# A change to a kernel

A Trainium2 kernel in raw Bass. Each change is traced through the code before it is run; then its result is given, and at the end why.

## The inputs

From the reference program:

~~~python
kernel_name = 'mk_adaln_ffn_d4_seqx_r8_2e5187'
~~~

The reference program's inputs, by name, type and shape:

~~~text
x: float32 [64, 32, 512]
cond_128: float32 [64, 128]
fside_S_0: float32 [32]
L0_cond_weight: float32 [32, 8, 9]
L0_cond_c_weight: float32 [32, 128]
L0_ffn_base_W: float32 [512, 512]
L0_ffn_gate_W: float32 [28, 512]
L0_ffn_lora_A: float32 [28, 8, 512]
L0_ffn_lora_B: float32 [28, 512, 8]
L1_cond_W0: float32 [128, 128]
L1_cond_b0: float32 [128]
L1_cond_W1: float32 [128, 128]
L1_cond_b1: float32 [128]
L1_cond_W2: float32 [128, 8]
L1_cond_b2: float32 [8]
L1_cond_weight: float32 [8, 32, 32, 1]
L1_cond_bias_k: float32 [8, 32]
L1_ffn_w: float32 [512, 512]
L1_ffn_b: float32 [512]
L2_cond_W0: float32 [128, 128]
L2_cond_b0: float32 [128]
L2_cond_W1: float32 [128, 128]
L2_cond_b1: float32 [128]
L2_cond_W2: float32 [128, 8]
L2_cond_b2: float32 [8]
L2_cond_weight: float32 [8, 32, 32, 1]
L2_cond_bias_k: float32 [8, 32]
L2_ffn_W_gate: float16 [1792, 512]
L2_ffn_W_up: float16 [1792, 512]
L2_ffn_W_down: float16 [512, 1792]
L3_cond_W0: float32 [128, 128]
L3_cond_b0: float32 [128]
L3_cond_W1: float32 [128, 128]
L3_cond_b1: float32 [128]
L3_cond_W2: float32 [128, 8]
L3_cond_b2: float32 [8]
L3_cond_weight: float32 [8, 32, 32, 1]
L3_cond_bias_k: float32 [8, 32]
L3_ffn_gate_w: float32 [513, 3]
L3_ffn_gate_b: float32 [3]
L3_ffn_w1: float32 [3, 512, 512]
L3_ffn_b1: float32 [3, 512]
L3_ffn_w2: float32 [3, 512, 512]
L3_ffn_b2: float32 [3, 512]
~~~

## The kernel

This version passes the check below. Parts that the changes do not touch are left out, as marked.

~~~python
from contextlib import ExitStack
import concourse.bass as bass
from concourse import mybir
F32 = mybir.dt.float32
F32R = mybir.dt.float32r
I32 = mybir.dt.int32
BF16 = mybir.dt.bfloat16
U32 = mybir.dt.uint32
ALU = mybir.AluOpType
ACT = mybir.ActivationFunctionType
AX = mybir.AxisListType
P = 128
BATCH, CH, D = 64, 32, 512
BPT = P // CH
TILES = BATCH // BPT
GT = 4
GROUPS = TILES // GT
# ... lines 18 to 31 left out
AGW = CH * CH
AGB = AGW + CH
# ... lines 34 to 36 left out
MT = M2 // P
W2_CHUNKS = 7
E3 = 3
FT = D // P
VIS = int(CH * 0.3)
LAG2, HSLOTS = 2, 3
SLOTS, SINGLE, EARLY = BATCH // BPT, 14, 10
LAST = GROUPS - 1
W1_AT = MT * D
LL, RB, G, NG, I1, MISS, I2, DD, EE, ABS, GA, TMP = 0, 24, 36, 48, 60, 72, 84, 96, 104, 112, 116, 140
# ... lines 47 to 52 stand in the diff
        self.eng, self.sem, self.base, self.k = eng, sem, 0, 0
    def begin(self, base):
        self.base, self.k = base, 0
    def link(self, ins):
        self.k += 1
        ins.then_inc(self.sem, 1)
        self.eng.wait_ge(self.sem, self.base + self.k)
def parts(a, b):
    (ah, al), (bh, bl) = a, b
    return ((ah, bh), (ah, bl), (al, bh))
def flags(code):
    return code % 2, code // 2
def build(nc, x_rows, x_taps, cond_t, fside, cw_t, conv_w, l0_w, l0_ga, l0_lb,
          mlp_w01, mlp_w2, mlp_b01, mlp_b2, mix_w, l1_w, l1_b,
          wg, wu, wd, gate_w, gate_w_last, gate_b, w1, b1, w2, b2, out):
    with ExitStack() as ctx:
# ... lines 69 to 86 left out
        ag23 = sb("ag23", [P, 2 * TILES, CH], F32)
# ... lines 88 to 128 left out
        wgr = sb("wgr", [P, MT * D], F32R)
        wur = sb("wur", [P, MT * D], F32R)
# ... lines 131 to 137 left out
        with ExitStack() as st:
# ... lines 139 to 174 left out
            ag1 = sb("ag1", [P, TILES, CH], F32, st)
# ... lines 176 to 188 left out
        with ExitStack() as st:
            hth = sb("hth", [P, 2, D], F32R, st)
            htl = sb("htl", [P, 2, D], F32R, st)
            ob = sb("ob", [P, 2, D], F32, st)
# ... lines 193 to 198 left out
        xgt, xgb = (xc[:, 0], xc[:, 1], bdf[:].rearrange("p n o -> p (n o)")), raw3
# ... lines 200 to 221 left out
        bank = [ctx.enter_context(nc.psum_tensor(f"bank{i}", [P, 512], F32)) for i in range(8)]
# ... lines 223 to 232 left out
        s_m1, s_g1, s_at, s_att, s_atc, s_agc = (
            sem(f"s_{n}") for n in "m1 g1 at att atc agc".split())
# ... lines 235 to 237 left out
        (s_taph, s_tapl, s_cv, s_cvs, s_tt, s_t0h, s_t0l, s_ga, s_gd, s_ge, s_hm, s_ht, s_hth, s_htl, s_base, s_y0,
         s_x1, s_x1h, s_x1l, s_x1b, s_bdf, s_bdh, s_bdl, s_cd1, s_c1, s_qb, s_qt, s_qtc, s_y1, s_yt, s_x2) = (
            sem(f"s1_{n}") for n in ("taph tapl cv cvs tt t0h t0l ga gd ge hm ht hth htl base y0 "
# ... lines 241 to 249 left out
        s_gate, s_up, s_sil, s_hf, s_hh, s_hl, s_down = (sem(f"s2_{n}") for n in "gate up sil hf hh hl down".split())
# ... lines 251 to 253 left out
        (s_k, s_x3h, s_x3l, s_c3, s_te, s_lg, s_rsum, s_dd, s_ee, s_miss, s_gates, s_cls, s_clsd, s_ranks,
         s_hot, s_perm, s_idx) = (sem(f"r_{n}") for n in ("k x3h x3l c3 te lg rsum dd ee miss gates cls clsd ranks "
                                                         "hot perm idx").split())
        (s_xt, s_xth, s_xtl, s_pre, s_s1, s_f1, s_f2, s_hw, s_tr, s_hth3, s_htl3, s_dn, s_out) = (
            sem(f"s3_{n}") for n in "xt xth xtl pre s1 f1 f2 hw tr hth htl dn out".split())
        d_end, s_prod = sem("d3_end"), sem("s3_prod")
# ... lines 260 to 262 left out
        def _(sp):
# ... lines 264 to 293 left out
            def tables(l):
                sp.wait_ge(d_agg, 16 * (l + 1))
                mixed = aggd[l * BATCH:(l + 1) * BATCH, :].rearrange("(t b) n -> b t n", b=BPT)
                for b in range(BPT):
                    rows = slice(CH * b, CH * (b + 1))
                    dst = ag1[rows] if l == 0 else ag23[rows, (l - 1) * TILES:l * TILES]
                    sp.dma_start(dst, mixed[b, :, 0:AGW].rearrange("t (i o) -> i t o", i=CH)).then_inc(d_tab, 16)
                for b in range(BPT):
                    rows = slice(CH * b, CH * (b + 1))
                    sp.dma_start(bcol23[rows, (l - 1) * TILES:l * TILES] if l else bcol1[rows],
# ... lines 304 to 316 left out
            def load_bias():
                sp.dma_start(bias23[:].rearrange("p (b o) -> p b o", o=CH),
# ... lines 319 to 372 left out
            for s in range(GROUPS):
# ... lines 374 to 380 left out
                if s < LAST:
                    load_rest(s + 1)
            sp.wait_ge(s_down, LAST * MT + 11)
            sp.dma_start(b1c[:], b1.rearrange("e d -> (e d)").partition_broadcast(P)).then_inc(d_b1, 16)
            sp.wait_ge(s_down, GROUPS * MT)
            sp.dma_start(b2c[:], b2.rearrange("e d -> (e d)").partition_broadcast(P)).then_inc(d_b2, 16)
            store_xres(LAST)
            store_rows(LAST)
            sp.wait_ge(s_idx, 2)
# ... lines 390 to 400 stand in the diff
            nc.gpsimd.memset(mask4[:], 1.0).then_inc(s_const, 1)
            nc.gpsimd.memset(first[:], 0.0).then_inc(s_const, 1)
            nc.gpsimd.memset(ones[:], 1.0).then_inc(s_const, 1)
            nc.gpsimd.iota(iota[:], [[1, E0]], base=0, channel_multiplier=0,
                           allow_small_or_imprecise_dtypes=True).then_inc(s_const, 1)
            pool.wait_ge(s_const, 5)
            nc.gpsimd.affine_select(out=ident[:], in_=ident[:], compare_op=ALU.not_equal, fill=1.0, base=0,
                                    pattern=[[-1, P]], channel_multiplier=1).then_inc(s_const, 1)
            nc.gpsimd.affine_select(out=mask4[:], in_=mask4[:], compare_op=ALU.is_ge, fill=0.0, base=0,
                                    pattern=[[-CH, BPT]], channel_multiplier=1).then_inc(s_const, 1)
            nc.gpsimd.affine_select(out=first[:].rearrange("p (b c) -> p b c", c=CH),
                                    in_=first[:].rearrange("p (b c) -> p b c", c=CH), compare_op=ALU.not_equal,
                                    fill=1.0, base=0, pattern=[[-CH, BPT], [0, CH]], channel_multiplier=1).then_inc(s_const, 1)
            pool.wait_ge(s_const, 8)
            nc.gpsimd.affine_select(out=mask4[:], in_=mask4[:], compare_op=ALU.is_ge, fill=0.0, base=CH - 1,
                                    pattern=[[CH, BPT]], channel_multiplier=-1).then_inc(s_const, 1)
            pool.wait_ge(s_const, 9)
            def block_diag(dst, table):
                for n in range(dst.shape[1]):
                    ins = nc.gpsimd.tensor_tensor(
                        dst[:, n].rearrange("p (b o) -> p b o", b=BPT),
                        table[:, n:n + 1, :].to_broadcast([P, BPT, CH]),
                        mask4[:].unsqueeze(2).to_broadcast([P, BPT, CH]), ALU.mult)
# ... lines 424 to 454 left out
            def diag_full(at):
                block_diag(bdf[:], ag23[:, at:at + GT]).then_inc(s_gf, 1)
# ... lines 457 to 459 left out
            def x_lo(c, j):
                pool.wait_ge(s_xch, c * GT + j + 1)
                nc.gpsimd.tensor_tensor(xcl[:, j % 2], xc[:, j % 2], xch[:, j % 2].bitcast(F32), ALU.subtract).then_inc(s_xclp, 1)
# ... lines 463 to 467 left out
            def load_w2(q, matrices):
                cols = slice(q * W2_COLS, (q + 1) * W2_COLS)
                for dst, src in matrices:
                    pool.dma_start(dst[:, cols], src[:, cols]).then_inc(d_w2, 16)
            def step(t):
                x1_lo(t - 1)
                diag_lo(t - 1)
                if t + 2 < TILES:
                    tap_lo(t + 2)
                diag_tile(t)
                x1_bias(t - 1)
                if t == 8:
                    pool.wait_ge(d_tab, 16 * 5 * BPT)
# ... lines 481 to 489 stand in the diff
                    pool.wait_ge(s_w0l, KT)
                    pool.wait_ge(s_gas, 2)
# ... lines 492 to 497 stand in the diff
                pool.dma_start(mix3[r * MIX:(r + 1) * MIX].rearrange("k c l n -> k c (l n)"),
                               part.rearrange("q l n -> q (l n)")).then_inc(d_mst, 16)
            pool.wait_ge(d_mix, 16)
            nc.gpsimd.tensor_scalar(mixh[:], mixr[:], 1.0, 1.0, ALU.mult, ALU.mult).then_inc(s_mix, 1)
            pool.wait_ge(s_mix, 1)
            stack_rows(0, mixh[:])
            stack_rows(2, mixh[:])
            pool.wait_ge(s_mix, 2)
            stack_rows(1, mixl[:])
# ... lines 507 to 526 left out
            def split3(e):
                at = W1_AT + e * 8 * D
                for half in range(2):
                    done = 8 * e + 4 * half
                    if done:
                        pool.wait_ge(s_w3, done)
                    pool.dma_start(raw3[:], w1[:, e, 2 * half:2 * half + 2]).then_inc(d_raw, 16)
                    pool.wait_ge(d_raw, 16 * (2 * e + half + 1))
                    for k in range(2):
                        hi = slice(at + (2 * half + k) * D, at + (2 * half + k + 1) * D)
                        nc.gpsimd.tensor_scalar(wda[:, hi], raw3[:, k], 1.0, 1.0, ALU.mult, ALU.mult).then_inc(s_w3, 1)
                    for k in range(2):
                        hi = slice(at + (2 * half + k) * D, at + (2 * half + k + 1) * D)
                        lo = slice(hi.start + KT * D, hi.stop + KT * D)
                        pool.wait_ge(s_w3, done + k + 1)
# ... lines 542 to 544 left out
            def late_load(n):
                kind, k = LATE_W[n]
                src = w2[:, k // FT, k % FT] if kind == "w2" else w1[:, 2, k]
                pool.dma_start(raw3[:, n % 2], src).then_inc(d_late[n % 2], 16)
            def late_split(n):
                kind, k = LATE_W[n]
                if kind == "w2":
                    pool.wait_ge(s_up, LAST * MT + k + 1)
                    hi, lo = wgr[:, k * D:(k + 1) * D], wur[:, k * D:(k + 1) * D]
                else:
                    pool.wait_ge(s_down, LAST * MT + KT + k + 1)
# ... lines 556 to 563 left out
            def constants():
# ... lines 565 to 569 left out
                nc.gpsimd.iota(bval[:], [[0, P]], base=0, channel_multiplier=CH,
# ... lines 571 to 575 left out
                nc.gpsimd.iota(pio[:], [[-CH, BPT]], base=0, channel_multiplier=1,
                               allow_small_or_imprecise_dtypes=True).then_inc(s_k, 1)
                pool.wait_ge(s_k, 9)
                def blocks(m, op, base, step, channel):
                    view = m[:].rearrange("p (b c) -> p b c", c=CH)
                    return nc.gpsimd.affine_select(out=view, in_=view, compare_op=op, fill=0.0, base=base,
                                                   pattern=[[step, BPT], [0, CH]], channel_multiplier=channel).then_inc(s_k, 1)
                blocks(mvis, ALU.is_ge, 0, -CH, 1)
                blocks(mtxt, ALU.is_ge, -VIS, -CH, 1)
                nc.gpsimd.affine_select(out=selw[:, 60:64], in_=selw[:, 60:64], compare_op=ALU.not_equal, fill=1.0, base=0,
                                        pattern=[[-CH, BPT]], channel_multiplier=1).then_inc(s_k, 1)
# ... lines 587 to 589 left out
                blocks(mvis, ALU.is_ge, VIS - 1, CH, -1)
                blocks(mtxt, ALU.is_ge, CH - 1, CH, -1)
# ... lines 592 to 594 left out
            def ahead(c):
                diag_full(c * GT)
                diag_rest(2 * c - 1)
                x_lo(c, 0)
                x_lo(c, 1)
# ... lines 600 to 615 left out
            pool.wait_ge(s_cond, GROUPS * GT)
# ... lines 617 to 629 left out
            def table(rows, t):
                return rows[0:LAST * GTOK] if t < EARLY else rows[:]
            def row(t):
                return bass.IndirectOffsetOnAxis(ap=idx[:, t:t + 1], axis=0)
            def gather_t(t):
                pool.wait_ge(s_idx, 1 if t < EARLY else 2)
                pool.wait_ge(d_tsd, 16 * (LAST if t < EARLY else GROUPS))
                if t == 2:
                    pool.wait_ge(s_gl, 2 * GROUPS)
# ... lines 639 to 641 left out
            def gather_g(t):
                pool.wait_ge(d_gsd, 16 * (LAST if t < EARLY else GROUPS))
                if t >= 4:
                    pool.wait_ge(s_hw, FIRST_PASS[t - 3])
                nc.gpsimd.indirect_dma_start(xgg[:, t % 4], None, table(gsd, t), row(t)).then_inc(d_gg[t % 4], 16)
            def gather_b(t):
                pool.wait_ge(d_st, 16 * (LAST if t < EARLY else GROUPS))
                if t >= 2:
                    pool.wait_ge(s_out, t - 1)
                nc.gpsimd.indirect_dma_start(xgb[:, t % 2], None, table(xd2, t), row(t)).then_inc(d_gb[t % 2], 16)
            def bias_rows(t):
                pool.wait_ge(d_gb[t % 2], 16 * (t // 2 + 1))
                first_, end = BIAS_SUMS[t], BIAS_SUMS[t + 1]
                for n in range(first_, end):
# ... lines 656 to 658 left out
                    nc.gpsimd.tensor_tensor(xgb[:, t % 2], xgb[:, t % 2], prods[n - first_], ALU.add).then_inc(ch_xb, 1)
            def scatter(t):
                pool.wait_ge(s_out, t + 1)
                nc.gpsimd.indirect_dma_start(out.rearrange("t p d -> (t p) d"), row(t), ob[:, t % 2], None).then_inc(d_out[t % 2], 16)
# ... lines 663 to 675 left out
            for t in range(SLOTS - 1):
                scatter(t)
                if t + 2 < SLOTS:
                    gather_b(t + 2)
                if t + 4 < SLOTS and t + 4 != EARLY:
                    gather_t(t + 4)
                if t + 3 < SLOTS:
                    gather_g(t + 3)
                if t + 2 < SLOTS:
# ... lines 685 to 688 left out
        def _(act):
# ... lines 690 to 889 left out
            for s in range(GROUPS):
                c = s - 1
                for m in range(MT):
# ... lines 893 to 901 left out
                    if m >= HSLOTS:
                        act.wait_ge(s_down, s * MT + m - HSLOTS + 1)
# ... lines 904 to 925 left out
            def tokens_hi(t):
                act.wait_ge(s_xt, t + 1)
                if t >= 2:
                    act.wait_ge(s_pre, FIRST_PASS[t - 1])
                nc.scalar.activation(xch[:, t % 2], bank[3][:], ACT.Copy).then_inc(s_xth, 1)
            def hidden3_hi(p):
                act.wait_ge(s_tr, p + 1)
                if p >= 2:
                    act.wait_ge(s_dn, p - 1)
                nc.scalar.activation(hth[:, p % 2], bank[7 - p % 2][:], ACT.Copy).then_inc(s_hth3, 1)
            def functions(p):
                kind = PASSES[p][1]
                act.wait_ge(s_s1, p + 1)
                if p >= 2:
                    act.wait_ge(s_hw, p - 1)
                if kind != "1":
                    nc.scalar.activation(f1[:, p % 2], s1[:, p % 2], ACT.Tanh, scale=1.0 if kind in "A0" else 0.5).then_inc(s_f1, 1)
                if kind in "AB1":
                    nc.scalar.activation(f2[:, p % 2], s1[:, p % 2], ACT.Gelu).then_inc(s_f2, 1)
            def bias_products(t):
                if t == 0:
                    act.wait_ge(d_b2, 16)
                    act.wait_ge(s_gf, 2 * GROUPS)
                    act.wait_ge(s_tf, KT)
                act.wait_ge(d_gg[t % 4], 16 * (t // 4 + 1))
                if t < SINGLE:
                    act.wait_ge(s_idx, 1 if t < EARLY else 2)
                    lacks = flags(act.value_load(meta[0:1, t:t + 1], min_val=0, max_val=2))
                    rows_ = [b2c[:, bass.ds(lacks[0] * D, D)], b2c[:, bass.ds(2 * D - lacks[1] * D, D)]]
                    gates = (GF, GS)
                else:
                    rows_, gates = [b2c[:, e * D:(e + 1) * D] for e in range(E3)], (A0, G1, G2)
                if t:
                    act.wait_ge(ch_xb, BIAS_SUMS[t])
                for dst, src, g in zip(prods, rows_, gates):
                    nc.scalar.activation(dst, src, ACT.Copy, scale=xgg[:, t % 4, g:g + 1]).then_inc(s_prod, 1)
# ... lines 962 to 972 stand in the diff
                    bias_products(1)
                if p == FIRST_PASS[t] + 1 and t + 1 < SLOTS and t:
                    bias_products(t + 1)
                if p == 0:
                    x3_last_hi(0)
                if 2 <= p < 2 + GT:
                    rows_out(LAST, p - 2)
                if 2 <= p < 1 + GT:
                    x3_last_hi(p - 1)
                if p == 12:
                    route_exp(LAST)
            hidden3_hi(len(PASSES) - 1)
            act.wait_ge(s_idx, 2)
# ... lines 986 to 996 stand in the diff
            chain = Chain(dve, ch_set)
            v.memset(junk[:], 1.0).then_inc(s_junk, 1)
            dve.wait_ge(s_cvw, 1)
            v.tensor_tensor(cvl[:], conv_raw[:], cvh[:].bitcast(F32), ALU.subtract).then_inc(s_cvw, 1)
            dve.wait_ge(s_gas, 1)
            v.tensor_tensor(gal[:], ga_raw[:], gah[:].bitcast(F32), ALU.subtract).then_inc(s_gas, 1)
            def t0_lo(t):
                dve.wait_ge(s_t0h, t + 1)
                v.tensor_tensor(t0l[:].rearrange("p a n -> p (a n)"), p_tt[:], t0h[:].rearrange("p a n -> p (a n)").bitcast(F32),
# ... lines 1006 to 1009 left out
            def rows(n):
                return attm[:, n, :].unsqueeze(2).to_broadcast([BATCH, COND_LAYERS, MIX])
            def softmax_one():
# ... lines 1013 to 1017 left out
                v.tensor_tensor(att[:], att[:], rows(0), ALU.subtract).then_inc(s_at, 1)
            def softmax_two():
# ... lines 1020 to 1022 left out
                chain.link(v.tensor_tensor(att[:], atte[:], rows(2), ALU.mult))
# ... lines 1024 to 1087 left out
            def gated(t):
# ... lines 1089 to 1102 left out
                v.tensor_tensor(hm[:].rearrange("p (e r) -> p e r", r=RANK),
                                p_ga[:, 0:ER].rearrange("p (e r) -> p e r", r=RANK),
                                g0[:, 2].unsqueeze(2).to_broadcast([P, E0, RANK]), ALU.mult).then_inc(s_hm, 1)
# ... lines 1106 to 1152 left out
            def x_lo(c, tiles=(2, 3)):
                for j in tiles:
                    dve.wait_ge(s_xch, c * GT + j + 1)
                    v.tensor_tensor(xcl[:, j % 2], xc[:, j % 2], xch[:, j % 2].bitcast(F32), ALU.subtract).then_inc(s_xcld, 1)
# ... lines 1157 to 1159 left out
                def lo(kt):
                    dve.wait_ge(s_th, kt + 1)
                    v.tensor_tensor(tl[:, kt], tf[:, kt], th[:, kt].bitcast(F32), ALU.subtract).then_inc(s_tld, 1)
                for kt in range(KT):
                    v.tensor_tensor(tf[:, kt], p_pre[kt][:], bias23[:], ALU.add).then_inc(s_tf, 1)
                    if kt == 2:
                        lo(1)
                lo(3)
            def t_lo_p(c):
# ... lines 1169 to 1178 stand in the diff
            row_sum_0(TILES - 1)
            x_lo(0, (3,))
            t_rows()
            scaled_back(TILES - 2)
            quantised(TILES - 1)
            route = Chain(dve, ch_rt)
            blend = Chain(dve, ch_b)
            def col(n, w=GT):
                return rt[:, n:n + w]
# ... lines 1188 to 1202 left out
            def shares(c):
# ... lines 1204 to 1207 left out
                route.link(v.scalar_tensor_tensor(col(TMP + 16), ps[:, GT:2 * GT], 1.0 / ((CH - VIS) * D), col(TMP + 12),
# ... lines 1209 to 1214 left out
            def others(c):
# ... lines 1216 to 1232 left out
                for n, (x, y) in enumerate(((ab, ac), (nab, bc), (nac, nbc))):
                    v.tensor_tensor(col(I1 + GT * n), x, y, ALU.mult)
                for n, (x, y) in enumerate(((nab, nac), (ab, nbc), (ac, bc))):
# ... lines 1236 to 1273 left out
            def remaining():
                dve.wait_ge(s_clsd, GROUPS)
# ... lines 1276 to 1309 left out
            def indices(ph):
                ps = bank[2 if ph else 3]
                t0, n, u = ((0, EARLY, EARLY), (EARLY, SLOTS - EARLY, SINGLE - EARLY))[ph]
                dve.wait_ge(s_perm, ph + 1)
                part = idf[:, 0, 0:n * BPT].rearrange("p (t q) -> p t q", q=BPT)
# ... lines 1315 to 1318 left out
                route.link(v.tensor_tensor(part, ps[:, 128:128 + n * BPT].rearrange("p (t q) -> p t q", q=BPT),
                                           mask4[:].unsqueeze(1).to_broadcast([P, n, BPT]), ALU.mult))
                route.link(v.tensor_reduce(idf[:, 1, 0:n], part, AX.X, ALU.add))
                v.tensor_copy(meta[0:1, t0:t0 + u], ps[0:1, 256:256 + u])
                v.tensor_scalar(idx[:, t0:t0 + n], idf[:, 1, 0:n], pmod[:], None, ALU.add).then_inc(s_idx, 1)
            for s in range(GROUPS):
                c = s - 1
                for m in range(MT):
# ... lines 1327 to 1346 left out
                    if s < LAST and MT - GT < m < MT - 1:
                        x_lo(s + 1, (m - (MT - GT) + 1,))
                if s < LAST:
                    t_lo_p(s + 1)
                    residual(s, s_down, (s + 1) * MT)
# ... lines 1352 to 1357 left out
            def b1_add(p, v1, v2):
                kind = PASSES[p][1]
# ... lines 1360 to 1362 left out
                at = {"A": v1, "B": v2, "0": 0, "1": D, "2": 2 * D}[kind]
                v.tensor_tensor(s1[:, p % 2], bank[(p + 1) % 2][:], b1c[:, bass.ds(at, D)] if kind in "AB" else b1c[:, at:at + D],
                                ALU.add).then_inc(s_s1, 1)
            def hidden3_lo(p):
                dve.wait_ge(s_hth3, p + 1)
                v.tensor_tensor(htl[:, p % 2], bank[7 - p % 2][:], hth[:, p % 2].bitcast(F32), ALU.subtract).then_inc(s_htl3, 1)
            def activated(p):
                t, kind = PASSES[p]
                a, b, h, x = f1[:, p % 2], f2[:, p % 2], hw[:, p % 2], s1[:, p % 2]
                def gate(n):
                    return xgg[:, t % 4, n:n + 1]
                tanhs = sum(k != "1" for _, k in PASSES[:p + 1])
                gelus = sum(k in "AB1" for _, k in PASSES[:p + 1])
                if p == FIRST_PASS[t]:
                    dve.wait_ge(d_gg[t % 4], 16 * (t // 4 + 1))
                if kind != "1":
                    dve.wait_ge(s_f1, tanhs)
                if p >= 2:
                    dve.wait_ge(s_tr, p - 1)
                if kind == "A":
                    blend.link(v.tensor_scalar(a, a, gate(A0), None, ALU.mult))
                    dve.wait_ge(s_f2, gelus)
                    v.scalar_tensor_tensor(h, b, gate(A1), a, ALU.mult, ALU.add).then_inc(s_hw, 1)
                elif kind == "B":
                    v.scalar_tensor_tensor(a, a, 1.0, x, ALU.add, ALU.mult)
                    dve.wait_ge(s_f2, gelus)
                    blend.link(v.tensor_scalar(b, b, gate(B1), None, ALU.mult))
                    v.scalar_tensor_tensor(h, a, gate(B2), b, ALU.mult, ALU.add).then_inc(s_hw, 1)
                elif kind == "0":
                    v.tensor_scalar(h, a, gate(A0), None, ALU.mult).then_inc(s_hw, 1)
                elif kind == "1":
                    dve.wait_ge(s_f2, gelus)
                    v.tensor_scalar(h, b, gate(G1), None, ALU.mult).then_inc(s_hw, 1)
                else:
# ... lines 1397 to 1407 stand in the diff
                    dve.wait_ge(s_idx, 1 if t < EARLY else 2)
                    lacks = flags(dve.value_load(meta[0:1, t:t + 1], min_val=0, max_val=2))
# ... lines 1410 to 1421 stand in the diff
                    x3_lo(0)
                if 2 <= p < 1 + GT:
                    x3_lo(p - 1)
                if 3 <= p < 3 + 2 * GT:
                    logits(LAST, (p - 3) // 2, ((0, 1), (2,))[(p - 3) % 2])
                if p == 11:
                    shares(LAST)
                if p == 12:
                    others(LAST)
# ... lines 1431 to 1441 left out
            hidden3_lo(len(PASSES) - 1)
            tile_out(SLOTS - 1)
        @block.tensor
        def _(pe):
            mm = nc.tensor.matmul
            def conv(t):
# ... lines 1448 to 1451 left out
                for s in range(SHIFTS):
                    for w, x in parts((cvh[:, s], cvl[:, s]), (taph[:, :, s:s + P], tapl[:, :, s:s + P])):
                        last = mm(p_cv[:].rearrange("p (b n) -> p b n", b=BPT), w, x, start=(n == 0), stop=(n == 3 * SHIFTS - 1))
# ... lines 1455 to 1464 left out
            def keep_busy(n):
                for _ in range(n):
                    mm(bank[3][:], junk[:].bitcast(BF16)[:, 0:P], junk[:].bitcast(BF16)[:, 0:512], start=True, stop=True)
# ... lines 1468 to 1470 left out
            mm(bank[7][:, 0:BATCH], cw4[:], condt[:], start=True, stop=True).then_inc(s_m1, 1)
            pe.wait_ge(d_mlp, 64)
            for l in range(COND_LAYERS):
                mm(bank[5][:, l * BATCH:(l + 1) * BATCH], mw01[:, l, 0], condt[:], start=True, stop=True).then_inc(s_m1, 1)
# ... lines 1475 to 1477 left out
            for l in range(COND_LAYERS):
                mm(bank[6][:, l * BATCH:(l + 1) * BATCH], mw01[:, l, 1], hid1[:, l], start=True, stop=True).then_inc(s_m1, 1)
# ... lines 1480 to 1483 left out
            def scores():
                pe.wait_ge(s_g1, 2 * COND_LAYERS + 1)
                for l in range(COND_LAYERS):
                    last = mm(bank[4][0:BATCH, l * MIX:(l + 1) * MIX], hid2[:, l], mw2[:, l], start=True, stop=True)
# ... lines 1488 to 1494 left out
            def mixed(l):
# ... lines 1496 to 1499 left out
                for dst, c0, c1_ in ((bank[5], 0, 3), (bank[6], 3, 6), (bank[4], 6, 8)):
                    last = mm(dst[0:BATCH, 0:(c1_ - c0) * MIXC].rearrange("b (c n) -> b c n", n=MIXC), attt[:, l],
                              mix3[:, c0:c1_, l], start=True, stop=True)
                last.then_inc(s_att, 1)
            def features(dst, weights, stop, ready=None):
                n = 0
                for k in range(PH):
                    if ready:
                        pe.wait_ge(ready, k + 1)
                    for x, w in ((t0h, weights[0]), (t0h, weights[1]), (t0l, weights[0])):
                        last = mm(dst, x[:, k], w[:, k, :], start=(n == 0), stop=(stop and n == 3 * PH - 1),
                                  skip_group_check=True)
# ... lines 1512 to 1524 left out
            def hidden(t):
                pe.wait_ge(s_hm, t + 1)
# ... lines 1527 to 1531 left out
            def lora(t):
# ... lines 1533 to 1535 left out
                for b in range(2):
                    for n, (x, w) in enumerate(parts((hts[:, 0, b], hts[:, 1, b]), (lbh[:, b], lbl[:, b]))):
                        last = mm(p_y0[t % 2][:], x, w, start=False, stop=(b == 1 and n == 2), skip_group_check=True)
                last.then_inc(s_y0, 1)
            def mix1(t):
# ... lines 1541 to 1546 left out
                for n, (w, x) in enumerate(parts((bd1h[:, t % 2], bd1l[:, t % 2]), (x1h[:], x1l[:]))):
                    last = mm(p_c1[:], w, x, start=(n == 0), stop=(n == 2))
# ... lines 1549 to 1558 left out
            def linear1(t):
# ... lines 1560 to 1562 left out
                for k in range(KT):
                    last = mm(p_y1[:], qt[:, k], wq[:, k], start=(k == 0), stop=(k == KT - 1))
# ... lines 1565 to 1602 left out
            def cond(tiles, last_tile=False):
                pe.wait_ge(s_gl, 1)
                for j in tiles:
# ... lines 1606 to 1609 left out
                    for kt in (0, 1, 3, 2):
                        if j == 0 and kt == 2 and last_tile:
                            pe.wait_ge(s_htl, TILES)
                        cols = slice(kt * P, (kt + 1) * P)
                        xp = (xch[:, j % 2, cols], xcl[:, j % 2, cols])
                        for n, (x, w) in enumerate(parts(xp, (bdh[:, j], bdl[:, j]))):
                            last = mm(p_pre[kt][:, j * P:(j + 1) * P], x, w, start=(n == 0), stop=(n == 2))
                    last.then_inc(s_cond, 1)
            def cond2(c, j):
# ... lines 1619 to 1629 left out
                for k, (w, y) in enumerate(parts((bdh[:, j], bdl[:, j]), (xch[:, j % 2], xcl[:, j % 2]))):
                    last = mm(bank[3][:], w, y, start=(k == 0), stop=(k == 2))
# ... lines 1632 to 1657 left out
            def down2(s, m, first_=False):
# ... lines 1659 to 1661 left out
                for j in range(GT):
                    for n, h in enumerate((hh, hl)):
                        last = mm(p_acc[j][:], h[:, m % HSLOTS, j * P:(j + 1) * P], wda[:, m * D:(m + 1) * D],
                                  start=(m == 0 and n == 0), stop=(m == MT - 1 and n == 1), skip_group_check=True)
                last.then_inc(s_down, 1)
            def cond3(c, j):
                out_ = bank[2 if c == LAST else 3]
# ... lines 1669 to 1671 left out
                pe.wait_ge(s_gl, min(2 * c + 3, 2 * GROUPS))
# ... lines 1673 to 1675 left out
                elif n == c * GT:
                    pe.wait_ge(s_sil, GROUPS * MT)
# ... lines 1678 to 1680 left out
                for k, (w, y) in enumerate(parts((bdh[:, j], bdl[:, j]), x)):
                    last = mm(out_[:], w, y, start=(k == 0), stop=(k == 2))
                last.then_inc(s_c3, 1)
            def router_sums(c):
                ps = bank[2 if c == LAST else 3]
                pe.wait_ge(s_lg, (c + 1) * GT)
                mm(ps[:, 0:GT], mvis[:], rt[:, ABS:ABS + GT], start=True, stop=True)
                mm(ps[:, GT:2 * GT], mtxt[:], rt[:, ABS:ABS + GT], start=True, stop=True)
                mm(ps[:, 32:44], first[:], rt[:, LL:LL + 12], start=True, stop=True).then_inc(s_rsum, 1)
            def class_rows(c):
                ps = bank[2 if c == LAST else 3]
                pe.wait_ge(s_miss, c + 1)
                for j in range(GT):
                    at = 60 - BPT * (c * GT + j)
                    last = mm(ps[0:BATCH, 48:51], selw[:, at:at + BATCH],
                              rt[:, MISS:MISS + 12].rearrange("p (e j) -> p e j", e=E3)[:, :, j], start=(j == 0), stop=(j == GT - 1))
                last.then_inc(s_cls, 1)
            def ranks(ph):
                ps = bank[2 if ph else 3]
                pe.wait_ge(s_clsd, (LAST, GROUPS + 1)[ph])
                kinds = (cls, clb)[ph]
                mm(ps[0:BATCH, 56:59], low[:], kinds[:], start=True, stop=True)
                mm(ps[0:BATCH, 60:63], ones[0:BATCH, 0:BATCH], kinds[:], start=True, stop=True).then_inc(s_ranks, 1)
            def left_ranks():
                pe.wait_ge(s_hot, 2)
                mm(bank[2][0:BATCH, 64:65], low[:], srt[:, 72:73], start=True, stop=True).then_inc(s_ranks, 1)
            def permutation(ph):
                ps = bank[2 if ph else 3]
                n, u = ((4 * EARLY, EARLY), (BATCH - 4 * EARLY, SINGLE - EARLY))[ph]
                pe.wait_ge(s_hot, (1, 3)[ph])
                mm(ps[:, 128:128 + n], bval[:], hot[:, 0:n], start=True, stop=True)
                firsts = hot[:, 0:u * BPT].rearrange("p (t q) -> p t q", q=BPT)[:, :, 0]
                mm(ps[0:1, 256:256 + u], cls[:, 0:1], firsts, start=True, stop=False)
                mm(ps[0:1, 256:256 + u], cls[:, 2:3], firsts, start=False, stop=False)
                mm(ps[0:1, 256:256 + u], cls[:, 2:3], firsts, start=False, stop=True).then_inc(s_perm, 1)
# ... lines 1716 to 1723 left out
            def rhs(tensor, at, dynamic):
                return tensor[:, bass.ds(at, D)] if dynamic else tensor[:, at:at + D]
            def pre3(p, at):
                t, kind = PASSES[p]
                dynamic = kind in "AB"
# ... lines 1729 to 1733 left out
                if p < 2:
                    pe.wait_ge(s_hf, GROUPS * MT - 1 + p)
                else:
                    pe.wait_ge(s_s1, p - 1)
                for k in range(KT):
                    cols = slice(k * P, (k + 1) * P)
                    w = (rhs(wda, at + k * D, dynamic), rhs(wda, at + (KT + k) * D, dynamic))
                    for n, (x, y) in enumerate(parts((xch[:, t % 2, cols], xcl[:, t % 2, cols]), w)):
                        last = mm(bank[(p + 1) % 2][:], x, y, start=(k == 0 and n == 0), stop=(k == KT - 1 and n == 2))
                last.then_inc(s_pre, 1)
            def hidden3_t(p):
# ... lines 1745 to 1749 left out
                for k in range(FT):
                    last = nc.tensor.transpose(bank[7 - p % 2][:, k * P:(k + 1) * P], hw[:, p % 2, k * P:(k + 1) * P], ident[:])
                last.then_inc(s_tr, 1)
            def down3(p, at):
                t, kind = PASSES[p]
                dynamic = kind in "AB"
                out_ = bank[5 - t % 2][:]
                begins, ends = p == FIRST_PASS[t], p + 1 == FIRST_PASS[t + 1]
                pe.wait_ge(s_htl3, p + 1)
                if p == 0:
                    pe.wait_ge(s_w4, 32)
                if begins:
                    if t < 2:
# ... lines 1763 to 1774 stand in the diff
                    pe.wait_ge(d_w2, 16 * 3 * W2_CHUNKS)
                for m in range(MT):
                    for w, done, b in ((wgr, s_gate, 0), (wur, s_up, 1)):
                        if b and m >= 1:
                            pe.wait_ge(s_sil, s * MT + m)
                        if not b and m >= 2:
                            pe.wait_ge(s_hf, s * MT + m - 1)
                        for kt in range(KT):
                            if m == 0 and b == 0:
                                wait_t(s, kt)
                            for n, x in enumerate((th, tl)):
                                last = mm(p_pre[(2 * m + b) % 3][:], w[:, (m * KT + kt) * P:(m * KT + kt + 1) * P], x[:, kt],
                                          start=(kt == 0 and n == 0), stop=(kt == KT - 1 and n == 1))
                        last.then_inc(done, 1)
                        if s == 0 and (m, b) == (1, 1):
# ... lines 1790 to 1809 stand in the diff
                    for m in range(MT - LAG2, MT):
                        down2(s, m)
            tokens_t(0)
            down2(LAST, MT - 2)
            at1, at2 = [None] * len(PASSES), [None] * len(PASSES)
            for p, (t, kind) in enumerate(PASSES):
                if p == FIRST_PASS[t] and t < SINGLE:
                    pe.wait_ge(s_idx, 1 if t < EARLY else 2)
                    lacks = flags(pe.value_load(meta[0:1, t:t + 1], min_val=0, max_val=2))
                    at1[p], at2[p] = W1_AT + lacks[0] * (8 * D), lacks[0] * (KT * D)
                    at1[p + 1], at2[p + 1] = lacks[1] * (W1_AT + 8 * D), 2 * KT * D - lacks[1] * (KT * D)
                elif t >= SINGLE:
                    e = int(kind)
                    at1[p], at2[p] = (W1_AT, W1_AT + 8 * D, 0)[e], e * KT * D
# ... lines 1824 to 1830 stand in the diff
                if p >= 1:
                    hidden3_t(p - 1)
                if p >= 2:
                    down3(p - 2, at2[p - 2])
                if p == 11:
                    router_sums(LAST)
                if p == 13:
                    class_rows(LAST)
                if p == 14:
                    ranks(1)
                if p == 15:
                    left_ranks()
                if p == 16:
                    permutation(1)
            hidden3_t(len(PASSES) - 1)
            down3(len(PASSES) - 2, at2[len(PASSES) - 2])
            down3(len(PASSES) - 1, at2[len(PASSES) - 1])
# ... lines 1848 to 1850 left out
def kernel(**inputs):
# ... lines 1852 to 1860 left out
    padded = _np.zeros((BATCH, CH, PH * MW), v["x"].dtype)
    padded[:, :, PH:PH + D] = v["x"]
    x_taps = padded.reshape(BATCH, CH, MW, PH).transpose(3, 1, 0, 2).reshape(P, BATCH, MW)
    w = v["L0_cond_weight"]
    gc = CH // CONV_GROUPS
    conv_w = _np.zeros((PH, CH, SHIFTS, PH, CH), w.dtype)
    for s in range(PH):
        for j in range(SHIFTS):
            for p in range(PH):
                if 0 <= PH * j + s - p < TAPS:
                    for g in range(CONV_GROUPS):
                        o = slice(g * gc, (g + 1) * gc)
# ... lines 1873 to 1875 left out
    host = {
# ... lines 1877 to 1903 left out
        "w2": v["L3_ffn_w2"].reshape(E3, FT, P, D).transpose(2, 0, 1, 3),
# ... lines 1905 to 1915 left out
    return r.results[0]["out_0_dram"].reshape(BATCH, CH, D)
~~~

## The check

Each version is built for the chip and then run in the instruction-level simulator with its race detector on. The run must end, and the outputs must be finite and agree with the reference within bounds. A version can fail by a data race, a semaphore race, a deadlock, NaN or inf, wrong values, a read of memory that it has not written, or a refusal by the build. The simulator fills memory that was never written with NaN and refuses most reads of bytes that still belong to an earlier tile. The race detector takes semaphore waits and drains, with what follows from them, as order. Queue order serves between TensorE's matmuls and transposes, except in the row-tile case below; on another engine it does not order a compute instruction's write after an earlier compute instruction's read, whatever the distance. It also counts as data races, when nothing orders them, two engines on one PSUM bank and 32-partition quadrant, reads included; two matmuls from different row tiles of one tiling mode into one bank and quadrant; and two Pool instructions in which different Q7 cores both read or both write the same 16 partitions, the cores being counted from each operand's start partition. A wait on an engine's compute instruction covers its earlier compute instructions. Most reads of SBUF or PSUM bytes last written under another tensor's name are refused, padding included.

## Change 1, to the kernel above

~~~diff
--- before.py
+++ after.py
@@ -47,6 +47,7 @@
 A0, A1, B1, B2, G1, G2, GF, GS = range(8)
 BIAS_SUMS = [2 * t if t <= SINGLE else 2 * SINGLE + 3 * (t - SINGLE) for t in range(SLOTS + 1)]
 PASSES = [(t, k) for t in range(SINGLE) for k in "AB"] + [(t, k) for t in range(SINGLE, SLOTS) for k in "012"]
+HALVES = (slice(0, D // 2), slice(D // 2, D))
 FIRST_PASS = [2 * t if t <= SINGLE else 2 * SINGLE + 3 * (t - SINGLE) for t in range(SLOTS + 1)]
 class Chain:
     def __init__(self, eng, sem):
@@ -390,11 +391,12 @@
             rows = [sp.value_load(idx[CH * q:CH * q + 1, SLOTS - 1:SLOTS], min_val=0, max_val=(BATCH - 1) * CH) for q in (0, 1)]
             sp.wait_ge(d_out[0], 16 * SLOTS // 2)
             sp.wait_ge(d_out[1], 16 * (SLOTS // 2 - 1))
-            sp.wait_ge(s_out, SLOTS)
-            for q, at in zip((0, 1), rows):
-                sp.dma_start(out.rearrange("t p d -> (t p) d")[bass.ds(at, CH), :],
-                             ob[CH * q:CH * (q + 1), (SLOTS - 1) % 2]).then_inc(d_end, 16)
-            sp.wait_ge(d_end, 16 * BPT)
+            for n, part in enumerate(HALVES):
+                sp.wait_ge(s_out, SLOTS + n)
+                for q, at in zip((0, 1), rows):
+                    sp.dma_start(out.rearrange("t p d -> (t p) d")[bass.ds(at, CH), part],
+                                 ob[CH * q:CH * (q + 1), (SLOTS - 1) % 2, part]).then_inc(d_end, 16)
+            sp.wait_ge(d_end, 16 * 2 * BPT)
         @block.gpsimd
         def _(pool):
             nc.gpsimd.memset(ident[:], 0.0).then_inc(s_const, 1)
@@ -481,9 +483,6 @@
                     diag_full(0)
                 if t == 10:
                     diag_rest(0)
-                if t == TILES - 2:
-                    x_lo(0, 0)
-                    x_lo(0, 1)
                 if t == 2:
                     pool.wait_ge(d_agg, 16 * COND_LAYERS)
                     pool.wait_ge(s_wqt, 4)
@@ -492,6 +491,10 @@
                     pool.wait_ge(s_lbs, 2)
                     pool.wait_ge(s_atc, 1)
                 load_w2((t - 2) // 2, ((wgr, wg), (wur, wu)) if t % 2 else ((wda, wd),))
+                if t == TILES - 2:
+                    pool.wait_ge(s_hm, t + 1)
+                    x_lo(0, 0)
+                    x_lo(0, 1)
                 x_after_1(t - 2)
             tap_lo(0)
             def stack_rows(r, part):
@@ -962,11 +965,13 @@
             tokens_hi(0)
             nc.scalar.activation(rt[:, 192:193], ones[:, 0:1], ACT.Gelu)
             for p, (t, kind) in enumerate(PASSES):
-                if p + 1 == FIRST_PASS[t + 1] and t + 1 < SLOTS:
+                if p == 0:
+                    functions(p)
+                if p == FIRST_PASS[t] and t + 1 < SLOTS:
                     tokens_hi(t + 1)
                 if p >= 1:
                     hidden3_hi(p - 1)
-                functions(p)
+                    functions(p)
                 if p == 1:
                     bias_products(0)
                 if p == 2:
@@ -986,11 +991,12 @@
             rows = [act.value_load(idx[CH * q:CH * q + 1, SLOTS - 1:SLOTS], min_val=0, max_val=(BATCH - 1) * CH) for q in (2, 3)]
             act.wait_ge(d_out[0], 16 * SLOTS // 2)
             act.wait_ge(d_out[1], 16 * (SLOTS // 2 - 1))
-            act.wait_ge(s_out, SLOTS)
-            for q, at in zip((2, 3), rows):
-                act.dma_start(out.rearrange("t p d -> (t p) d")[bass.ds(at, CH), :],
-                              ob[CH * q:CH * (q + 1), (SLOTS - 1) % 2]).then_inc(d_end, 16)
-            act.wait_ge(d_end, 16 * BPT)
+            for n, part in enumerate(HALVES):
+                act.wait_ge(s_out, SLOTS + n)
+                for q, at in zip((2, 3), rows):
+                    act.dma_start(out.rearrange("t p d -> (t p) d")[bass.ds(at, CH), part],
+                                  ob[CH * q:CH * (q + 1), (SLOTS - 1) % 2, part]).then_inc(d_end, 16)
+            act.wait_ge(d_end, 16 * 2 * BPT)
         @block.vector
         def _(dve):
             v = nc.vector
@@ -1169,10 +1175,10 @@
                 for kt in range(KT):
                     dve.wait_ge(s_th, c * KT + kt + 1)
                     v.tensor_tensor(tl[:, kt], p_pre[kt][:], th[:, kt].bitcast(F32), ALU.subtract).then_inc(s_tld, 1)
-            def residual(c, done, value):
+            def residual(c, done, value, pieces=(3, 2, 1, 0)):
                 dve.wait_ge(done, value)
                 dve.wait_ge(d_xres, (c + 1) * 16)
-                for j in (3, 2, 1, 0):
+                for j in pieces:
                     v.tensor_tensor(xres[:, j], p_acc[j][:], xres[:, j], ALU.add).then_inc(s_res, 1)
             quantised(TILES - 2)
             x_lo(0, (2,))
@@ -1397,11 +1403,12 @@
                     blend.link(v.scalar_tensor_tensor(a, a, 1.0, x, ALU.add, ALU.mult))
                     v.tensor_scalar(h, a, gate(B2), None, ALU.mult).then_inc(s_hw, 1)
             def tile_out(t):
-                dve.wait_ge(s_dn, FIRST_PASS[t + 1])
                 dve.wait_ge(ch_xb, BIAS_SUMS[t + 1])
                 if t >= 2:
                     dve.wait_ge(d_out[t % 2], 16 * (t // 2))
-                v.tensor_tensor(ob[:, t % 2], bank[5 - t % 2][:], xgb[:, t % 2], ALU.add).then_inc(s_out, 1)
+                for n, part in enumerate(HALVES if t == SLOTS - 1 else (slice(0, D),)):
+                    dve.wait_ge(s_dn, FIRST_PASS[t + 1] + n)
+                    v.tensor_tensor(ob[:, t % 2, part], bank[5 - t % 2][:, part], xgb[:, t % 2, part], ALU.add).then_inc(s_out, 1)
             tokens_lo(0)
             for p, (t, kind) in enumerate(PASSES):
                 if p == FIRST_PASS[t] and t < SINGLE:
@@ -1410,12 +1417,15 @@
                     v1, v2 = lacks[0] * D, 2 * D - lacks[1] * D
                 b1_add(p, v1, v2)
                 if p == 0:
-                    residual(LAST, s_down, GROUPS * MT)
-                if p + 1 == FIRST_PASS[t + 1] and t + 1 < SLOTS:
+                    activated(p)
+                    residual(LAST, s_down, GROUPS * MT, (3,))
+                if p == FIRST_PASS[t] and t + 1 < SLOTS:
                     tokens_lo(t + 1)
+                if p == 0:
+                    residual(LAST, s_down, GROUPS * MT, (2, 1, 0))
                 if p >= 1:
                     hidden3_lo(p - 1)
-                activated(p)
+                    activated(p)
                 if p >= 2 and p - 1 == FIRST_PASS[PASSES[p - 2][0] + 1]:
                     tile_out(PASSES[p - 2][0])
                 if p == 0:
@@ -1763,12 +1773,14 @@
                         pe.wait_ge(s_res, LAST * GT + 3 + t)
                     else:
                         pe.wait_ge(s_out, t - 1)
-                for k in range(FT):
-                    cols = slice(k * P, (k + 1) * P)
-                    w = (rhs(wgr, at + k * D, dynamic), rhs(wur, at + k * D, dynamic))
-                    for n, (x, y) in enumerate(parts((hth[:, p % 2, cols], htl[:, p % 2, cols]), w)):
-                        last = mm(out_, x, y, start=(begins and k == 0 and n == 0), stop=(ends and k == FT - 1 and n == 2))
-                last.then_inc(s_dn, 1)
+                for part in HALVES if p == len(PASSES) - 1 else (slice(0, D),):
+                    for k in range(FT):
+                        cols = slice(k * P, (k + 1) * P)
+                        w = (rhs(wgr, at + k * D, dynamic)[:, part], rhs(wur, at + k * D, dynamic)[:, part])
+                        for n, (x, y) in enumerate(parts((hth[:, p % 2, cols], htl[:, p % 2, cols]), w)):
+                            last = mm(out_[:, part], x, y, start=(begins and k == 0 and n == 0), stop=(ends and k == FT - 1 and n == 2),
+                                      skip_group_check=t == SLOTS - 1)
+                    last.then_inc(s_dn, 1)
             for s in range(GROUPS):
                 c = s - 1
                 if s == 0:
@@ -1790,20 +1802,24 @@
                             integers_t(TILES - 1)
                         if s == 0 and (m, b) == (2, 0):
                             linear1(TILES - 1)
+                        if s == LAST and (m, b) == (8, 0):
+                            router_sums(c)
+                        if s == LAST and (m, b) == (9, 0):
+                            class_rows(c)
+                        if s == LAST and (m, b) == (11, 0):
+                            ranks(0)
+                        if s == LAST and (m, b) == (12, 0):
+                            permutation(0)
                     if s >= 1 and 2 <= m < 6:
                         cond3(c, m - 2)
                     if s < LAST and m >= MT - GT:
                         cond2(s + 1, m - (MT - GT))
                     if m >= LAG2:
                         down2(s, m - LAG2, s == 0)
-                    if s >= 1 and m == 7:
+                    if 1 <= s < LAST and m == 7:
                         router_sums(c)
-                    if s >= 1 and m == 8:
+                    if 1 <= s < LAST and m == 8:
                         class_rows(c)
-                    if s == LAST and m == 10:
-                        ranks(0)
-                    if s == LAST and m == 11:
-                        permutation(0)
                 if s < LAST:
                     pe.wait_ge(s_hf, (s + 1) * MT)
                     features_t(s + 1)
@@ -1824,7 +1840,7 @@
                 pre3(p, at1[p])
                 if p == 0:
                     down2(LAST, MT - 1)
-                if p + 1 == FIRST_PASS[t + 1] and t + 1 < SLOTS:
+                if p == FIRST_PASS[t] and t + 1 < SLOTS:
                     tokens_t(t + 1)
                 if 2 <= p < 2 + GT:
                     cond3(LAST, p - 2)
~~~

### Trace

1. Hunks in order.
 - `HALVES`: two 256-column slices.
 - SP and ACT tails: stores per half of `ob[..., 1, part]`, waits `s_out >= SLOTS + n`, `d_end` total doubled.
 - Pool `step(14)`: `x_lo(0, 0/1)` moved after `load_w2`, with a new wait on `s_hm`.
 - ACT pass loop: `functions(0)` first, `tokens_hi(t+1)` at a tile's first pass.
 - DVE `residual`: a `pieces` argument.
 - DVE `tile_out`: last tile in halves, with waits on `s_dn`.
 - DVE pass loop: `activated(0)` before the residual, residual split 3 / 2,1,0, `tokens_lo` earlier.
 - PE `down3`: last pass in column halves, two `s_dn` increments.
 - PE group loop: router steps of the last group move inside the `b` loop.
 - PE pass loop: `tokens_t(t+1)` at the first pass.

2. Constants. SLOTS = 64/4 = 16, SINGLE = 14, so PASSES has 28 + 6 = 34 entries and FIRST_PASS[16] = 34. TILES = 16, GROUPS = 4, LAST = 3.

3. Store tails. `s_out` counts 15 after tiles 0..14, 16 after tile 15's first half and 17 after the second. SP waits 16 and then 17, and each wait matches the half it sends. `d_end` receives 2 queues × 2 halves × 2 quarters × 16 = 128, and `16 * 2 * BPT` = 128. The full total needs every increment, so shared counting is harmless here. Pool's `scatter(t)` runs only to t = 14 and waits at most 15. These counts close.

4. Pool `x_lo` move. Step t = 14 now waits `s_hm >= 15`, which DVE's `gated(14)` supplies through `.then_inc(s_hm, 1)`. The calls that order `gated(14)` against Pool's products are left out. `x_lo` keeps its own `s_xch` waits, so its data ordering is unchanged.

5. ACT reorder. At p = 0, `functions(0)` waits `s_s1 >= 1`, given by `b1_add(0)`. Then `tokens_hi(1)` waits `s_xt >= 2`, which PE gives after `pre3(0)` and `down2(LAST, MT-1)`. For p >= 1 the order `hidden3_hi(p-1)`, `functions(p)` is kept. Could `tokens_hi(t+1)` overwrite `xch` still being read? It writes `xch[:, (t+1) % 2]`, last used by tile t-1, and waits `s_pre >= FIRST_PASS[t]`, which is all of that tile's passes. For t+1 = 2 this is 2, covering passes 0 and 1. That closes it; `tokens_lo`'s body is left out.

6. DVE order at p = 0. `b1_add(0)`, then `activated(0)` (needs `s_f1`, `s_f2`, both from `functions(0)`, and `d_gg[0]`), then the residual for piece 3, then `tokens_lo(1)`, then pieces 2, 1, 0. `residual` waits `s_down >= GROUPS * MT`; PE issues that last `down2` after `pre3(0)`, which does not need DVE's residual. `tokens_lo(1)` needs ACT's `tokens_hi(1)`, which needs PE's `tokens_t(1)`, issued before PE's `hidden3_t(0)`. No printed line makes a cycle. `down3` at t = 0 waits `s_res >= LAST * GT + 3`, that is pieces 3, 2, 1; the order of increments is unchanged.

7. Earlier `tokens_t(10)`. It now stands at p = 18 instead of 19 and needs the gather of tile 10, which needs `s_idx >= 2`. PE's `permutation(1)` is at p = 16, before it. The DVE call of `indices(1)` is in lines left out, so this cannot be settled further.

8. Router moves. At s = 3, c = 2, `router_sums(2)` follows the gate matmuls of m = 8, with `class_rows` at m = 9, `ranks(0)` at 11 and `permutation(0)` at 12. Each is about half a trip later than before and all use `bank[3]`, after the `cond3(2, 0..3)` at m = 2..5. The order among them is kept, and their waits (`s_lg`, `s_miss`, `s_clsd`, `s_hot`) travel with the functions. MT's definition is left out, so whether m = 12 exists is not printed; the DVE consumers' positions are left out too. Nothing printed breaks.

9. `down3`, last pass, p = 33, t = 15, kind "2". `begins` is false (FIRST_PASS[15] = 31) and `ends` is true. `out_ = bank[5 - t % 2][:]` is `bank[4]`. The first trip runs 4 × 3 = 12 matmuls into `out_[:, 0:256]`, then `last.then_inc(s_dn, 1)`. Earlier passes gave 33, so this makes 34. The second trip runs 12 matmuls into `out_[:, 256:512]` and makes 35. `start` stays false, so no written-bits are cleared and both halves accumulate on passes 31 and 32. Values are sound. Between the two trips PE has no wait.

10. `tile_out(15)`. For n = 0: `dve.wait_ge(s_dn, FIRST_PASS[t + 1] + n)` is 34, then `v.tensor_tensor(ob[:, 1, 0:256], bank[4][:, 0:256], ...)`. For n = 1 the wait is 35. Does anything keep the first read apart from the second trip of matmuls? The wait for 34 covers PE's instructions up to the first trip's last matmul only. `ch_xb` and `d_out` waits concern Pool and DMA. PE's second trip waits on nothing that DVE does after its read. So DVE reading columns 0:256 and PE writing columns 256:512 are unordered in both directions.

11. Do disjoint columns excuse this? `bank[i]` is allocated as `[P, 512]` F32, 2048 bytes per partition, so both halves are in a single bank, over all 128 partitions and so all four quadrants. The Trainium skill's PSUM page states that a TensorE write and a VectorE read on one bank and quadrant collide even at disjoint columns of the bank, and that a semaphore must guard by bank and quadrant. The check counts exactly that as a data race. The access pair from steps 9 and 10 meets the condition, and no line closes it.

12. Other effects of the halves. `rhs(...)[:, part]` is a further slice of a 512-column view, legal for static and dynamic offsets; p = 33 is static. `ob` halves are written before the DMA reads through `s_out`. No bytes are read unwritten.

13. Weighing. The open points in steps 4, 7 and 8 rest on lines left out and show no failure. The conflict on bank 4 between the second half of the last `down3` and the first half of `tile_out(15)` is present on every schedule as an unordered pair. The forecast is a data race of the PSUM bank kind, at the very end of the run.

Verdict before the run: it fails with a data race (chance of passing: 4 in 100).

### Result

The version failed with a data race.

~~~text
PsumBankConflict: PSUM bank conflict (core 0): DVE READ(bank4) and the earlier PE WRITE(bank4) both use PSUM bank 4, partitions 0-31, and nothing orders them: the earlier instruction is PE instruction #3551 and engine DVE is only synchronized with PE instructions through #3539.
Prior Instruction I-12624 :  PE Matmult out=[dt.float32@bank4_set+256:[[512, 128], [1, 256]]] in=[dt.float32r@wgr_set+5888:[[7168, 128], [1, 256]], dt.float32r@htl_set+896:[[1024, 128], [1, 128]]] start_tensor_calc=False stop_tensor_calc=True tile_size=(128, 128) tile_position=(0, 0)  update:S[s3_dn]++1
Current Instruction I-5730 : DVE TensorTensor wait:S[s3_dn]>=34 out=[dt.float32@ob_set+512:[[1024, 128], [1, 256]]] in=[dt.float32@bank4_set:[[512, 128], [1, 256]], dt.float32@raw3_set+512:[[1024, 128], [1, 256]]] op=AluOpType.add  update:S[s3_out]++1
~~~

## Trying a fix

Steps 9 to 11 found it: PE #3551 ends the second trip's 12 matmuls, DVE's `s_dn` >= 34 covers only #3539, and both use bank4. A repair must give the second half its own bank throughout tile 15; a wait for 35 would lose the overlap.

~~~diff
--- before.py
+++ after.py
@@ -1409,5 +1409,5 @@
                 for n, part in enumerate(HALVES if t == SLOTS - 1 else (slice(0, D),)):
                     dve.wait_ge(s_dn, FIRST_PASS[t + 1] + n)
-                    v.tensor_tensor(ob[:, t % 2, part], bank[5 - t % 2][:, part], xgb[:, t % 2, part], ALU.add).then_inc(s_out, 1)
+                    v.tensor_tensor(ob[:, t % 2, part], bank[2 if n else 5 - t % 2][:, part], xgb[:, t % 2, part], ALU.add).then_inc(s_out, 1)
             tokens_lo(0)
             for p, (t, kind) in enumerate(PASSES):
@@ -1774,12 +1774,13 @@
                     else:
                         pe.wait_ge(s_out, t - 1)
-                for part in HALVES if p == len(PASSES) - 1 else (slice(0, D),):
+                for part, dst in zip(HALVES, (out_, bank[2][:])) if t == SLOTS - 1 else ((slice(0, D), out_),):
                     for k in range(FT):
                         cols = slice(k * P, (k + 1) * P)
                         w = (rhs(wgr, at + k * D, dynamic)[:, part], rhs(wur, at + k * D, dynamic)[:, part])
                         for n, (x, y) in enumerate(parts((hth[:, p % 2, cols], htl[:, p % 2, cols]), w)):
-                            last = mm(out_[:, part], x, y, start=(begins and k == 0 and n == 0), stop=(ends and k == FT - 1 and n == 2),
+                            last = mm(dst[:, part], x, y, start=(begins and k == 0 and n == 0), stop=(ends and k == FT - 1 and n == 2),
                                       skip_group_check=t == SLOTS - 1)
-                    last.then_inc(s_dn, 1)
+                    if p == len(PASSES) - 1 or part.stop == D:
+                        last.then_inc(s_dn, 1)
             for s in range(GROUPS):
                 c = s - 1
~~~

Passes 31 to 33 accumulate columns 256:512 in bank 2, each half starting at pass 31, so the early DVE read shares no bank with PE's second trip. `s_dn` still reaches 33, 34 and 35. Bank 2 was last read by `indices(1)`, and PE waits `s_idx` >= 2 from tile 10 on. The remaining risk is a left-out later user of bank 2, which seems unlikely. Chance of passing: 88 in 100.

The patched version passed the check.

The check confirms that the split accumulation over passes 31 to 33 and its counts hold; it was not run on a chip. The patch cures the fault and keeps both halves, at the price of a second bank. The cause's "must give" is too strong: a wait for 35 also orders the pair, losing the overlap of the first half's add, and of the stores behind it, with the second half's matmuls. "Bank 2 was last read by `indices(1)`" guessed at left-out lines.

## Why change 1 failed

The deciding rule comes from the Trainium skill's PSUM page: accesses are guarded per bank and 32-partition quadrant, so disjoint columns do not separate two engines. Before the change, `down3` raised `s_dn` once, after all of a pass's matmuls, and `tile_out` waited for that count. A chip could return wrong outputs: the page measured this pairing raising `PSUM_COLLISION`, with colliding reads mostly wrong. This kernel on a chip: not run.

The trace in hindsight. The forecast was right, and steps 9 to 11 decided it. One remark in step 8 is false: it says that MT's definition is left out, but `MT = M2 // P` is printed and only the value of M2 is not. The run's message gives `wgr` a row of 7168 elements, which is `MT * D`, so MT is 14 and m = 12 exists. Nothing in the forecast rests on that remark. Steps 4, 7 and 8 rested partly on left-out lines: the order of `gated(14)`, the place of `indices(1)`, the value of MT and the DVE consumers of the router rows. The patched version keeps those moves, the `xch` reorder and the residual split, and it passed, so the check found no fault in them together; no run tested one of them alone.

To carry over. When a change splits a PSUM result by columns so that two engines may use different parts at the same time, reads included, check whether the parts share a 2 KiB bank and a 32-partition quadrant. If they do, a semaphore that guards each part by itself does not separate them: the accesses need an order between them, or different banks or quadrants.
